# A change to a kernel

A Trainium2 kernel in Tile for eight cores. Each change is traced through the code before it is run; then its result is given, and at the end why.

## The inputs

From the reference program:

~~~python
kernel_name = 'mk_adaln_d1_jaxref_r8_7c9596'
~~~

The reference program's inputs, by name, type and shape, before any split over the cores:

~~~text
L0_attn_x: bfloat16 [4, 1024, 128]
L0_attn_W_q: bfloat16 [128, 128]
L0_attn_W_k: bfloat16 [128, 128]
L0_attn_W_v: bfloat16 [128, 128]
L0_attn_W_o: bfloat16 [128, 128]
L0_attn_gn_weight: bfloat16 [128]
L0_attn_gn_bias: bfloat16 [128]
L0_ffn_router_w: bfloat16 [8, 128]
L0_ffn_router_b: bfloat16 [8]
L0_ffn_w1: bfloat16 [8, 512, 128]
L0_ffn_b1: bfloat16 [8, 512]
L0_ffn_w2: bfloat16 [8, 128, 512]
L0_ffn_b2: bfloat16 [8, 128]
L0_ffn_ln_w: bfloat16 [128]
L0_ffn_ln_b: bfloat16 [128]
L0_c: bfloat16 [4, 128]
L0_wmod: bfloat16 [128, 768]
~~~

## The kernel

This version passes the check below. Parts that the changes do not touch are left out, as marked.

~~~python
import numpy as np
import ml_dtypes
import concourse.bass as bass
import concourse.tile as tile
from concourse import mybir
BF = mybir.dt.bfloat16
F32 = mybir.dt.float32
U32 = mybir.dt.uint32
ALU = mybir.AluOpType
ACT = mybir.ActivationFunctionType
ENG = mybir.EngineType
RG = [list(range(8))]
AX = ("core_a", "core_b", "hbm")
NH, DH, T = 16, 8, 512
def input_shard_spec():
    return {
        "L0_attn_x": (("core_a", "core_b"), "hbm", None),
        "L0_c": (("core_a", "core_b"), None),
        "L0_ffn_w1": (AX, None, None),
        "L0_ffn_w2": (AX, None, None),
    }
def _consts():
    gam = 1.0 - 2.0 ** (-5.0 - np.arange(NH, dtype=np.float64))
    gch = np.repeat(gam, DH)
    p = np.arange(128)
    i = np.arange(T)
    ident = np.eye(128)
    qtab = gch[:, None] ** i[None, :] / np.sqrt(DH)
# ... lines 29 to 31 left out
    bd = (p[:, None] // 8 == p[None, :] // 8).astype(float)
    hm = ((p // 8) % 4)[:, None] == np.arange(4)[None, :]
    iota8 = np.broadcast_to(np.arange(8.0), (128, 8))
    zf = np.eye(128)
    zf[0, :] = -1.0
    zf[:, 0] = 0.0
    sel = np.zeros((128, 8, 128))
    sel[np.arange(8), np.arange(8), 0] = 1.0
    ca = np.concatenate([ident, mask, bd, iota8], 1).astype(ml_dtypes.bfloat16)
    cb = np.concatenate([qtab, vtab.reshape(128, 512)], 1).astype(ml_dtypes.bfloat16)
    bdg = bd * (gch**T)[:, None]
    cf = np.concatenate([bd / 16.0, bdg, hm.astype(float)], 1).astype(np.float32)
    cc = np.concatenate([zf, sel.reshape(128, 1024)], 1).astype(ml_dtypes.bfloat16)
    return ca, cb, cf, cc
def kernel(tc: tile.TileContext, ins: dict, outs: list) -> None:
    with tc.manual_schedule(
        engines={ENG.PE, ENG.DVE, ENG.Activation, ENG.Pool, ENG.SP}
    ):
        _body(tc, ins, outs)
def _body(tc, ins, outs):
    from contextlib import ExitStack
    nc = tc.nc
    x = ins["L0_attn_x"]
    out = outs[0]
    tabs = _consts()
    ca_d, cb_d, cf_d, cz_d = (
        nc.inline_tensor(t, name=f"tabs_{i}") for i, t in enumerate(tabs)
    )
    V, S_, PE, G = nc.vector, nc.scalar, nc.tensor, nc.gpsimd
    XAX = mybir.AxisListType.X
    with ExitStack() as es:
        pool = es.enter_context(tc.sbuf_pool(name="sb", bufs=1))
        work = es.enter_context(tc.sbuf_pool(name="wk", bufs=4))
        ps = es.enter_context(tc.psum_pool(name="ps", bufs=1))
        def sb(shape, dt, name):
            return pool.tile(shape, dt, name=name)
        def bank(b, shape, dt, name):
            return ps.tile(shape, dt, name=name, tag=f"bank{b}", bufs=1)
        w_mine = sb([128, 2, 512], BF, "w_mine")
        w1_all = sb([128, 8, 512], BF, "w1_all")
        w2_all = sb([128, 8, 512], BF, "w2_all")
        sx_mine = sb([128, 8], F32, "sx_mine")
        sx_all = sb([128, 18, 8], F32, "sx_all")
        st_mine = sb([128, 2], F32, "st_mine")
        st_all = sb([128, 8, 2], F32, "st_all")
        o_mine = sb([128, 4, 128], BF, "o_mine")
        o_all = [sb([128, 8, 256], BF, f"o_all{h}") for h in range(2)]
        x_own = sb([128, 4, 128], BF, "x_own")
        w1n = sb([128, 4, 128], BF, "w1n")
        w2n = sb([128, 512], BF, "w2n")
        wn = sb([128, 4, 128], BF, "wn")
        cat = sb([128, 328], BF, "cat")
        cbt = sb([128, 1024], BF, "cbt")
        czt = sb([128, 1152], BF, "czt")
        cft = sb([128, 260], F32, "cft")
        rwn = sb([8, 128], BF, "rwn")
        c_col = sb([128, 1], BF, "c_col")
        gn_col = sb([128, 2], BF, "gn_col")
        wmod = sb([128, 768], BF, "wmod")
        b1n = sb([8, 512], BF, "b1n")
        b1p = sb([128, 4, 512], BF, "b1p")
        b2n = sb([8, 128], BF, "b2n")
        rb = sb([1, 8], BF, "rb")
        lnw = sb([128, 128], BF, "lnw")
        lnb = sb([128, 128], BF, "lnb")
        vz = sb([128, 4, 4, 128], BF, "vz")
        eps5 = sb([128, 1], F32, "eps5")
        eps12 = sb([128, 1], F32, "eps12")
        mhalf = sb([128, 2], F32, "mhalf")
        xn2 = sb([128, 4, 128], BF, "xn2")
        sink = sb([128, 1], F32, "sink")
        def col(ap):
            return ap.rearrange("o c -> c o")
        vpid = V.partition_id()
        pslot = V.snap((vpid & 6) + 9 - (vpid & 1) * 9)
        cc = es.enter_context(
            tc.collective(
                replica_groups=RG,
                shared_outs=[
                    w1_all[:], w2_all[:], sx_all[:, 0:8, :], st_all[:],
                    o_all[0][:], o_all[1][:],
                ],
                sems=6,
            )
        )
        es.enter_context(nc.allow_non_contiguous_dma(reason="columns of 128"))
        sync = nc.sync
        sync.dma_start(out=x_own[:], in_=x[0].rearrange("(p n) c -> p n c", n=4))
# ... lines 120 to 132 stand in the diff
        G.dma_start(out=gn_col[:, 1:2], in_=col(ins["L0_attn_gn_bias"][None, :]))
# ... lines 134 to 152 stand in the diff
        qtab, vtab = cbt[:, 0:512], cbt[:, 512:1024]
        gavg, bdg, hm = cft[:, 0:128], cft[:, 128:256], cft[:, 256:260]
# ... lines 155 to 167 stand in the diff
        sc_rep = sb([128, 2, 128], BF, "sc_rep")
        st1 = sb([128, 4, 6], F32, "st1")
# ... lines 170 to 175 stand in the diff
        V.bn_stats(st1[:, 3, :], x_own[:, 3, :])
        V.tensor_tensor(scf[:], th[:], c_col[:], ALU.mult)
        for n in range(2):
            V.bn_aggr(mv1[:, n, :], st1[:, n, :])
        V.tensor_copy(sc[:, 0:1], scf[:])
# ... lines 181 to 224 stand in the diff
            V.tensor_scalar(
                xn[:, n, :], x_own[:, n, :], mv1[:, n, 0:1], rs1[:, n : n + 1],
# ... lines 227 to 258 stand in the diff
            return bass.AP(
                tensor=zv.tensor, offset=zv.offset, ap=[list(zv.ap[0])] + mr + [[1, 8]]
            )
        for t in range(4):
            V.tensor_tensor(
                vz_view(t, 0, 128, "mr"),
                v_ps[:, t, :].rearrange("p (r m e) -> p m r e", r=4, m=4),
                vtab[:, t * 128 : (t + 1) * 128].rearrange(
                    "p (r m e) -> p m r e", r=4, m=4
# ... lines 268 to 273 stand in the diff
        def scores(tp, r, b):
            sp = bank(b, [128, 512], F32, f"sc{tp}{r}")
            sc_ps[tp, r] = sp
            return sp
        def score_mm(tp, rs):
            for w in range(2):
                for r in rs:
                    for s in range(2):
                        c = 4 * tp + 2 * w + s
                        PE.matmul(
                            sc_ps[tp, r][64 * s : 64 * s + 64, w * 256 : w * 256 + 256],
                            lhsT=kT[32 * r : 32 * r + 32, c * 64 : c * 64 + 64],
                            rhs=qm[32 * r : 32 * r + 32, c, :, :],
                            start=True, stop=True,
                        )
        def score_copy(tp, r):
            S_.copy(Ar[:, 4 * tp + r, :], sc_ps[tp, r][:])
        def score_mask(tp, r, direct=False):
            src = sc_ps[tp, r][:] if direct else Ar[:, 4 * tp + r, :]
            V.tensor_tensor(
                A[r][:, 2 * tp : 2 * tp + 2].rearrange("p w m i -> p (w m) i"),
                src.rearrange("p (w i) -> p w i", i=64),
                mask[:, None, :].to_broadcast([128, 8, 64]),
                ALU.mult,
            )
# ... lines 299 to 307 stand in the diff
                sts[c // 4][:, c % 4, :], lhsT=ktok[0:p1, t, :],
                rhs=vz_view(t, 0, p1, "rm"), start=start, stop=True,
                skip_group_check=True,
            )
        def states(c):
            for t in range(c // 2):
                st_mm(c, t, 128, c == 4 and t == 0)
            if c % 2:
# ... lines 316 to 322 stand in the diff
        )
        inc_x = cc.remote_dma_broadcast_einops(
# ... lines 325 to 364 stand in the diff
                yt, u = y[t // 2, s], t % 2
                c = 2 * t + s
                cs = slice(c * 64, c * 64 + 64)
                if c > 0:
                    PE.matmul(
                        yt[:, u, :], lhsT=S[:, c, :], rhs=qT[:, cs],
                        start=(u == 0), stop=False, skip_group_check=True,
                    )
                for m in range(4):
                    for r in range(4):
                        PE.matmul(
                            yt[32 * r : 32 * r + 32, u, :],
                            lhsT=vz[64 * s : 64 * s + 64, t, m, 32 * r : 32 * r + 32],
# ... lines 378 to 396 stand in the diff
            values(2 * a + 1)
            for s in range(2):
                PE.matmul(
                    y[a, s][:], lhsT=Sp[:], rhs=qv[:, a, s], start=False, stop=True,
                    skip_group_check=True,
                )
# ... lines 403 to 408 stand in the diff
            ALU.mult, ALU.add,
        )
# ... lines 411 to 480 stand in the diff
                rhs=st_all[:, bass.ds(pbase + k, 1), :].rearrange("p o f -> p (o f)"),
                start=(k == 0), stop=(k == 1),
            )
        gm = sb([128, 1], F32, "gm")
        nv = sb([128, 1], F32, "nv")
        rsg = sb([128, 1], F32, "rsg")
        V.tensor_copy(gm[:], gs[:, 0:1])
        V.scalar_tensor_tensor(nv[:], gm[:], gm[:], gs[:, 1:2], ALU.mult, ALU.subtract)
        S_.activation(rsg[:], nv[:], ACT.Sqrt, bias=eps5[:], scale=-1.0)
# ... lines 490 to 496 stand in the diff
                start=True, stop=False, skip_group_check=True,
            )
            PE.matmul(
# ... lines 500 to 516 stand in the diff
        h2T = sb([128, 4, 128], BF, "h2T")
        x2b = sb([128, 4, 128], F32, "x2b")
        def ln2_stats(h):
            hs = slice(2 * h, 2 * h + 2)
            for n in (2 * h, 2 * h + 1):
                V.bn_stats(st3[:, n, :], x2[h][:, n % 2, :])
            for n in (2 * h, 2 * h + 1):
                V.bn_aggr(mv3[:, n, :], st3[:, n, :])
            S_.activation(rs3[:, hs], mv3[:, hs, 1], ACT.Sqrt, bias=eps5[:])
# ... lines 526 to 532 stand in the diff
                    rs3[:, n : n + 1], ALU.subtract, ALU.mult,
                )
                PE.transpose(x2t[:, n % 2, :], xn2[:, n, :], ident)
            S_.copy(x2b[:, hs, :], x2[h][:])
            V.tensor_copy(h2T[:, hs, :], x2t[:])
# ... lines 538 to 553 stand in the diff
                        u[:, j, :], lhsT=wf[:, e, f * 128 : (f + 1) * 128],
                        rhs=h2T[:, 2 * h : 2 * h + 2, :], start=True, stop=True,
                    )
                S_.activation(g[:, 2 * k : 2 * k + 2, :], u[:], ACT.Gelu)
            return g
        vb = {}
# ... lines 560 to 566 stand in the diff
                        v[:], lhsT=g[:, f, w * 128 : (w + 1) * 128],
                        rhs=w2_all[:, e, f * 128 : (f + 1) * 128],
                        start=(f == 0), stop=(f == 3),
                    )
        def combine(i):
            h, e = order[i]
            for w in range(2):
                n = 2 * h + w
                if e == 0:
                    V.tensor_scalar(
                        acc[:, n, :], vb[i, w][:], cw[:, n, 0:1], None, ALU.mult
                    )
                else:
                    V.scalar_tensor_tensor(
                        acc[:, n, :], vb[i, w][:], cw[:, n, e : e + 1], acc[:, n, :],
                        ALU.mult, ALU.add,
                    )
        gs_ = [layer1(0)]
        ln2_apply(1)
# ... lines 586 to 592 stand in the diff
            )
        gs_.append(layer1(1))
# ... lines 595 to 608 stand in the diff
        for k in range(2):
            V.tensor_tensor(
# ... lines 611 to 636 stand in the diff
                    i_ps[:, w, :], lhsT=h2T[:, n, :], rhs=rrf[:, 0:128],
                    start=True, stop=False,
                )
                PE.matmul(
                    i_ps[:, w, :], lhsT=cwT[:, n * 128 : (n + 1) * 128], rhs=b2n[:],
# ... lines 642 to 647 stand in the diff
        z = sb([128, 4, 128], F32, "z")
        def finish_half(h):
            hs = slice(2 * h, 2 * h + 2)
            for n in (2 * h, 2 * h + 1):
                V.bn_stats(st4[:, n, :], acc[:, n, :])
            for n in (2 * h, 2 * h + 1):
                V.bn_aggr(mv4[:, n, :], st4[:, n, :])
            if h == 0:
                G.tensor_scalar(rs4[:, hs], mv4[:, hs, 1], 1e-12, None, ALU.add)
                G.tensor_tensor(rs4[:, hs], rs4[:, hs], mhalf[:], ALU.pow)
            else:
                S_.activation(rs4[:, hs], mv4[:, hs, 1], ACT.Sqrt, bias=eps12[:])
            for n in (2 * h, 2 * h + 1):
                V.scalar_tensor_tensor(
                    z[:, n, :], acc[:, n, :], mv4[:, n, 0:1], lwg[:],
                    ALU.subtract, ALU.mult,
                )
            if h == 1:
                V.reciprocal(rs4[:, hs], rs4[:, hs])
        def send_half(h):
            hs = slice(2 * h, 2 * h + 2)
            for n in (2 * h, 2 * h + 1):
                V.scalar_tensor_tensor(
                    o_mine[:, n, :], z[:, n, :], rs4[:, n : n + 1], x2b[:, n, :],
                    ALU.mult, ALU.add,
                )
            return cc.remote_dma_broadcast_einops(
                o_all[h][:], o_mine[:, hs, :].rearrange("p n c -> p (n c)"),
                remote_sem=cc.sems[4 + h], repeat="R p f -> S p R f",
            )
        def store_half(h, inc):
            cc.wait_inc(cc.sems[4 + h], inc, acquire=[o_all[h][:]])
            dst = out[:, :, :].flatten().rearrange(
                "(r p h f) -> p r h f", r=8, p=128, h=2
            )
            sync.dma_start(out=dst[:, :, h, :], in_=o_all[h][:])
# ... lines 684 to 703 stand in the diff
        store_half(1, inc1)
~~~

## The check

Each version is built for the chip and then run in the instruction-level simulator with its race detector on. The run must end, and the outputs must be finite and agree with the reference within bounds. A version can fail by a data race, a semaphore race, a deadlock, NaN or inf, wrong values, a read of memory that it has not written, or a refusal by the build. The simulator fills memory that was never written with NaN and refuses most reads of bytes that still belong to an earlier tile. Tile gives a tile its slot at its first write; tiles of one tag take their slots in the order in which the code first writes them, while other ready work may be reordered; a deadlock over slots is found when the kernel is built. The race detector takes semaphore waits and drains, with what follows from them, as order. Queue order serves between TensorE's matmuls and transposes, except in the row-tile case below; on another engine it does not order a compute instruction's write after an earlier compute instruction's read, whatever the distance. It also counts as data races, when nothing orders them, two engines on one PSUM bank and 32-partition quadrant, reads included; two matmuls from different row tiles of one tiling mode into one bank and quadrant; and two Pool instructions in which different Q7 cores both read or both write the same 16 partitions, the cores being counted from each operand's start partition. A wait on an engine's compute instruction covers its earlier compute instructions. Most reads of SBUF or PSUM bytes last written under another tensor's name are refused, padding included.

## Change 1, to the kernel above

~~~diff
--- before.py
+++ after.py
@@ -120,13 +120,13 @@
         nc.scalar.dma_start(out=c_col[:], in_=col(ins["L0_c"][:, :]))
         sync.dma_start(out=cat[:], in_=ca_d[:, :])
         sync.dma_start(out=wmod[:], in_=ins["L0_wmod"][:, :])
+        sync.dma_start(out=wn[:, 2, :], in_=ins["L0_attn_W_v"][:, :])
+        sync.dma_start(out=wn[:, 1, :], in_=ins["L0_attn_W_k"][:, :])
         sync.dma_start(out=wn[:, 0, :], in_=ins["L0_attn_W_q"][:, :])
         sync.dma_start(
-            out=w1n[:], in_=ins["L0_ffn_w1"][0].rearrange("(f p) h -> p f h", f=4)
-        )
-        sync.dma_start(out=wn[:, 2, :], in_=ins["L0_attn_W_v"][:, :])
-        sync.dma_start(out=w2n[:], in_=ins["L0_ffn_w2"][0])
-        G.dma_start(out=wn[:, 1, :], in_=ins["L0_attn_W_k"][:, :])
+            out=w1n[:], in_=ins["L0_ffn_w1"][0].rearrange("(p f) h -> p f h", f=4)
+        )
+        G.dma_start(out=w2n[:], in_=ins["L0_ffn_w2"][0])
         G.dma_start(out=wn[:, 3, :], in_=ins["L0_attn_W_o"][:, :])
         G.dma_start(out=rwn[:], in_=ins["L0_ffn_router_w"][:, :])
         G.dma_start(out=gn_col[:, 0:1], in_=col(ins["L0_attn_gn_weight"][None, :]))
@@ -134,19 +134,18 @@
         sync.dma_start(out=cbt[:], in_=cb_d[:, :])
         sync.dma_start(out=cft[:], in_=cf_d[:, :])
         sync.dma_start(out=czt[:], in_=cz_d[:, :])
-        G.memset(b1p[:], 0.0)
         sync.dma_start(out=b1n[:], in_=ins["L0_ffn_b1"][:, :])
         sync.dma_start(
-            out=b1p[0:1, :, :],
-            in_=ins["L0_ffn_b1"].rearrange("(e two) f -> two e f", two=2)[0:1, :, :],
+            out=lnw[:], in_=ins["L0_ffn_ln_w"][None, :].broadcast_to([128, 128])
+        )
+        sync.dma_start(
+            out=lnb[:], in_=ins["L0_ffn_ln_b"][None, :].broadcast_to([128, 128])
         )
         sync.dma_start(out=b2n[:], in_=ins["L0_ffn_b2"][:, :])
         sync.dma_start(out=rb[:], in_=ins["L0_ffn_router_b"][None, :])
+        G.memset(b1p[:], 0.0)
         sync.dma_start(
-            out=lnw[:], in_=ins["L0_ffn_ln_w"][None, :].broadcast_to([128, 128])
-        )
-        sync.dma_start(
-            out=lnb[:], in_=ins["L0_ffn_ln_b"][None, :].broadcast_to([128, 128])
+            out=b1p[0:1, :, :], in_=ins["L0_ffn_b1"][None, 4:8, :]
         )
         ident, mask = cat[:, 0:128], cat[:, 128:192]
         bd, iota8 = cat[:, 192:320], cat[:, 320:328]
@@ -155,13 +154,18 @@
         zf = czt[:, 0:128]
         def sel(e, k=8):
             return czt[0:k, 128 + 128 * e : 256 + 128 * e]
+        wz = sb([128, 512], BF, "wz")
+        V.memset(wz[:], 0.0)
+        V.memset(eps5[:], 1e-5)
+        V.memset(sink[:], 0.0)
         V.memset(vz[:], 0.0)
         V.memset(sx_all[:, 8:18, :], 0.0)
-        V.memset(eps5[:], 1e-5)
         V.memset(eps12[:], 1e-12)
         V.memset(mhalf[:], -0.5)
         V.memset(xn2[:, :, 0:1], 1.0)
-        V.memset(sink[:], 0.0)
+        warm = bank(6, [128, 512], F32, "warm")
+        for _ in range(6):
+            PE.matmul(warm[:], lhsT=wz[:, 0:128], rhs=wz[:], start=True, stop=True)
         th = sb([128, 1], F32, "th")
         scf = sb([128, 1], F32, "scf")
         sc = sb([128, 2], BF, "sc")
@@ -170,6 +174,7 @@
         mv1 = sb([128, 4, 2], F32, "mv1")
         rs1 = sb([128, 4], F32, "rs1")
         S_.activation(th[:], c_col[:], ACT.Tanh, scale=0.5)
+        S_.activation(sink[:], sink[:], ACT.Sqrt)
         for n in range(3):
             V.bn_stats(st1[:, n, :], x_own[:, n, :])
         V.tensor_scalar(th[:], th[:], 0.5, 0.5, ALU.mult, ALU.add)
@@ -181,44 +186,27 @@
         for n in range(2, 4):
             V.bn_aggr(mv1[:, n, :], st1[:, n, :])
         V.tensor_tensor(sc[:, 1:2], scf[:], sc[:, 0:1], ALU.subtract)
+        S_.activation(rs1[:], mv1[:, :, 1], ACT.Sqrt, bias=eps5[:])
         G.tensor_copy(sc_rep[:], sc[:, :, None].to_broadcast([128, 2, 128]))
         mod_ps = bank(1, [128, 4], F32, "mod_ps")
         modc = sb([128, 4], F32, "modc")
         sa, ca1, sbm, cb1 = (modc[:, k : k + 1] for k in range(4))
-        wt_ps = bank(0, [128, 512], BF, "wt_ps")
+        wt_ps = bank(0, [128, 384], BF, "wt_ps")
         w1_ps = bank(2, [128, 512], BF, "w1_ps")
-        w2_ps = bank(3, [128, 512], BF, "w2_ps")
         wT = sb([128, 384], BF, "wT")
-        def wt(k):
-            PE.transpose(wt_ps[:, k * 128 : (k + 1) * 128], wn[:, k, :], ident)
         def mod_col(n, k):
             for j in range(2):
                 PE.matmul(
                     mod_ps[:, n : n + 1], lhsT=wmod[:, k * 128 : (k + 1) * 128],
                     rhs=sc[:, j : j + 1], start=(j == 0), stop=(j == 1),
                 )
-        wt(0)
-        for f in range(4):
-            PE.transpose(w1_ps[:, f * 128 : (f + 1) * 128], w1n[:, f, :], ident)
-        wt(2)
-        wt(1)
         for n, k in enumerate((0, 1, 3, 4)):
             mod_col(n, k)
-        for f in range(4):
-            PE.transpose(
-                w2_ps[:, f * 128 : (f + 1) * 128], w2n[:, f * 128 : (f + 1) * 128], ident
-            )
+        for k in (2, 1, 0):
+            PE.transpose(wt_ps[:, k * 128 : (k + 1) * 128], wn[:, k, :], ident)
         xn = sb([128, 4, 128], BF, "xn")
         hT = sb([128, 512], BF, "hT")
         hTv = hT[:].rearrange("c (p n) -> c n p", n=4)
-        S_.copy(w_mine[:, 0, :], w1_ps[:])
-        inc_w1 = cc.remote_dma_broadcast_einops(
-            w1_all[:], w_mine[:, 0, :], remote_sem=cc.sems[0], repeat="R p f -> S p R f"
-        )
-        S_.activation(rs1[:], mv1[:, :, 1], ACT.Sqrt, bias=eps5[:])
-        S_.copy(wT[:], wt_ps[:, 0:384])
-        V.tensor_copy(modc[:], mod_ps[:])
-        V.tensor_scalar(modc[:, 1:4:2], modc[:, 1:4:2], 1.0, None, ALU.add)
         V.reciprocal(rs1[:], rs1[:])
         xt = [bank(4 + h, [128, 2, 128], BF, f"xt{h}") for h in range(2)]
         for n in range(4):
@@ -227,32 +215,56 @@
                 ALU.subtract, ALU.mult,
             )
             PE.transpose(xt[n // 2][:, n % 2, :], xn[:, n, :], ident)
+            if n == 0:
+                V.tensor_copy(modc[:], mod_ps[:])
+            if n == 1:
+                V.tensor_scalar(modc[:, 1:4:2], modc[:, 1:4:2], 1.0, None, ALU.add)
+        S_.copy(wT[:], wt_ps[:])
         S_.activation(hTv[:, 0:2, :], xt[0][:], ACT.Identity, bias=sa, scale=ca1)
         V.tensor_scalar(hTv[:, 2:4, :], xt[1][:], ca1, sa, ALU.mult, ALU.add)
-        S_.copy(w_mine[:, 1, :], w2_ps[:])
+        for f in range(4):
+            PE.transpose(w1_ps[:, f * 128 : (f + 1) * 128], w1n[:, f, :], ident)
+        S_.copy(w_mine[:, 0, :], w1_ps[:])
+        inc_w1 = cc.remote_dma_broadcast_einops(
+            w1_all[:], w_mine[:, 0, :], remote_sem=cc.sems[0], repeat="R p f -> S p R f"
+        )
         q_ps = bank(0, [128, 512], F32, "q_ps")
         kT_ps = bank(4, [128, 512], F32, "kT_ps")
         v_ps = bank(6, [128, 4, 128], F32, "v_ps")
         k_ps = bank(7, [128, 4, 128], F32, "k_ps")
-        PE.matmul(q_ps[:], lhsT=wT[:, 0:128], rhs=hT[:], start=True, stop=True)
-        PE.matmul(kT_ps[:], lhsT=wT[:, 128:256], rhs=hT[:], start=True, stop=True)
         for dst, o in ((v_ps, 256), (k_ps, 128)):
             for t in range(4):
                 PE.matmul(
                     dst[:, t, :], lhsT=hT[:, t * 128 : (t + 1) * 128],
                     rhs=wT[:, o : o + 128], start=True, stop=True,
                 )
+        PE.matmul(q_ps[:], lhsT=wT[:, 0:128], rhs=hT[:], start=True, stop=True)
+        PE.matmul(kT_ps[:], lhsT=wT[:, 128:256], rhs=hT[:], start=True, stop=True)
+        g_ps = bank(1, [128, 256], F32, "g_ps")
+        for n, k in enumerate((2, 5)):
+            for j in range(2):
+                PE.matmul(
+                    g_ps[:, n * 128 : (n + 1) * 128], lhsT=sc_rep[:, j, :],
+                    rhs=wmod[:, k * 128 : (k + 1) * 128], start=(j == 0), stop=(j == 1),
+                )
+        o_ps = bank(5, [128, 136], BF, "o_ps")
+        PE.transpose(o_ps[:, 0:128], wn[:, 3, :], ident)
+        PE.transpose(o_ps[:, 128:136], rwn[:], ident[0:8, 0:8])
+        w2_ps = bank(3, [128, 512], BF, "w2_ps")
+        for f in range(4):
+            PE.transpose(w2_ps[:, f * 128 : (f + 1) * 128], w2n[:, f::4], ident)
         qT = sb([128, 512], BF, "qT")
         kT = sb([128, 512], BF, "kT")
         ktok = sb([128, 4, 128], BF, "ktok")
+        gsb = sb([128, 256], F32, "gsb")
+        owr = sb([128, 136], BF, "owr")
+        M = sb([128, 128], BF, "M")
         qm = sb([128, 8, 4, 64], BF, "qm")
         qTv = qT[:].rearrange("p (c i) -> p c i", i=64)
-        V.tensor_tensor(qT[:], q_ps[:], qtab, ALU.mult)
+        S_.copy(ktok[:], k_ps[:])
+        S_.copy(gsb[:], g_ps[:])
         S_.copy(kT[:], kT_ps[:])
-        for m in range(3):
-            V.tensor_scalar(qm[:, :, m, :], qTv, hm[:, m : m + 1], None, ALU.mult)
-        S_.mul(qm[:, :, 3, :], qTv, hm[:, 3:4])
-        S_.copy(ktok[:], k_ps[:])
+        S_.copy(owr[:], o_ps[:])
         def vz_view(t, p0, p1, order):
             zv = vz[p0:p1, t, :, :].rearrange("p m f -> p (m f)")
             mr = [[136, 4], [32, 4]] if order == "mr" else [[32, 4], [136, 4]]
@@ -268,6 +280,22 @@
                 ),
                 ALU.mult,
             )
+        V.tensor_tensor(qT[:], q_ps[:], qtab, ALU.mult)
+        S_.mul(qm[:, :, 3, :], qTv, hm[:, 3:4])
+        S_.copy(w_mine[:, 1, :], w2_ps[:])
+        for m in range(3):
+            V.tensor_scalar(qm[:, :, m, :], qTv, hm[:, m : m + 1], None, ALU.mult)
+        gab = sb([128, 256], F32, "gab")
+        gsg = sb([128, 256], F32, "gsg")
+        ga, gb = gab[:, 0:128], gab[:, 128:256]
+        wo = sb([128, 128], BF, "wo")
+        wog = sb([128, 128], BF, "wog")
+        gnf = sb([128, 2], F32, "gnf")
+        gnb_rep = sb([128, 128], BF, "gnb_rep")
+        G.tensor_copy(gnf[:], gn_col[:])
+        G.tensor_copy(gnb_rep[:], gn_col[:, 1:2].to_broadcast([128, 128]))
+        G.tensor_scalar(gsg[:], gsb[:], 0.25, -0.25, ALU.max, ALU.add)
+        G.tensor_scalar(gab[:], gsb[:], -0.25, None, ALU.min)
         A = [sb([128, 4, 4, 64], BF, f"a{r}") for r in range(4)]
         Ar = sb([128, 8, 512], BF, "Ar")
         sc_ps = {}
@@ -299,9 +327,6 @@
         S = sb([128, 8, 128], BF, "S")
         Sr = sb([128, 8, 128], BF, "Sr")
         stm = sb([128, 128], F32, "stm")
-        for r, b in zip(range(4), (2, 3, 5, 1)):
-            scores(0, r, b)
-        score_mm(0, range(4))
         sts = [bank(6, [128, 4, 128], F32, "stA"), bank(7, [128, 4, 128], F32, "stB")]
         def st_mm(c, t, p1, start):
             PE.matmul(
@@ -316,7 +341,8 @@
                 st_mm(c, c // 2, 64, False)
         for t in range(4):
             st_mm(0, t, 128, t == 0)
-        score_mask(0, 0, direct=True)
+        for c in range(1, 4):
+            states(c)
         V.tensor_tensor(stm[:], sts[0][:, 0, :], bdg, ALU.mult)
         V.tensor_reduce(
             sx_mine[:], stm[:].rearrange("p (h e) -> p e h", e=8), XAX, ALU.add
@@ -325,40 +351,79 @@
             sx_all[:, 0:8, :], sx_mine[:], remote_sem=cc.sems[1],
             repeat="R p f -> S p R f",
         )
+        G.tensor_tensor(gab[:], gab[:], gsg[:], ALU.add)
+        G.tensor_scalar(gsg[:], gsb[:], 0.0, 0.5, ALU.is_ge, ALU.mult)
+        G.tensor_tensor(gab[:], gab[:], gsg[:], ALU.add)
+        G.tensor_tensor(wo[:], owr[:, 0:128], ga, ALU.mult)
+        G.tensor_scalar(wog[:], wo[:], gnf[:, 0:1], None, ALU.mult)
         inc_w2 = cc.remote_dma_broadcast_einops(
             w2_all[:], w_mine[:, 1, :], remote_sem=cc.sems[2], repeat="R p f -> S p R f"
         )
+        for r, b in zip(range(4), (2, 1, 5, 3)):
+            scores(0, r, b)
+        score_mm(0, (0, 1, 2, 3))
+        S_.copy(Sr[:, 1:4, :], sts[0][:, 1:4, :])
+        score_mask(0, 0, direct=True)
         for r in range(1, 4):
             score_copy(0, r)
+        for c in range(4, 8):
+            states(c)
         scores(1, 0, 0)
         scores(1, 1, 4)
-        for c in range(1, 4):
-            states(c)
         score_mm(1, (0, 1))
-        for c in range(4, 8):
-            states(c)
         scores(1, 2, 2)
-        scores(1, 3, 3)
+        scores(1, 3, 1)
         score_mm(1, (2, 3))
-        S_.copy(Sr[:, 1:4, :], sts[0][:, 1:4, :])
         score_copy(1, 0)
-        score_copy(1, 1)
         S_.copy(Sr[:, 4:8, :], sts[1][:])
-        score_copy(1, 2)
         for r in range(1, 4):
-            score_mask(0, r)
+            score_copy(1, r)
+        score_mask(0, 1)
         V.tensor_tensor(
             S[:, 1:4, :], Sr[:, 1:4, :], bd[:, None, :].to_broadcast([128, 3, 128]),
             ALU.mult,
         )
+        score_mask(0, 2)
+        score_mask(0, 3)
+        Sp = sb([128, 128], BF, "Sp")
         score_mask(1, 0)
-        score_mask(1, 1)
+        cc.wait_inc(cc.sems[1], inc_x, acquire=[sx_all[:, 0:8, :]])
+        V.tensor_tensor(
+            Sp[:].rearrange("p (h e) -> p h e", e=8),
+            bd.rearrange("p (h e) -> p h e", e=8),
+            sx_all[:, bass.ds(pslot, 1), :].to_broadcast([128, 16, 8]),
+            ALU.mult,
+        )
         V.tensor_tensor(
             S[:, 4:8, :], Sr[:, 4:8, :], bd[:, None, :].to_broadcast([128, 4, 128]),
             ALU.mult,
         )
-        score_mask(1, 3, direct=True)
-        score_mask(1, 2)
+        for r in range(1, 4):
+            score_mask(1, r)
+        S_.mul(M[:], zf, cb1)
+        S_.copy(M[:, 0:1], sbm)
+        wf = sb([128, 8, 512], BF, "wf")
+        fb = {}
+        def fold_mm(e, b):
+            u = bank(b, [128, 512], F32, f"fold{e}")
+            fb[e] = u
+            PE.matmul(u[:], lhsT=M[:], rhs=w1_all[:, e, :], start=True, stop=e >= 4)
+            if e < 4:
+                PE.matmul(
+                    u[:].rearrange("p (f q) -> p f q", f=4), lhsT=sel(e),
+                    rhs=b1n[:].rearrange("e (q f) -> e f q", f=4),
+                    start=False, stop=True,
+                )
+        def fold_out(e):
+            if e < 4:
+                S_.copy(wf[:, e, :], fb[e][:])
+            else:
+                V.tensor_tensor(
+                    wf[:, e, :].rearrange("p (f q) -> p f q", f=4),
+                    fb[e][:].rearrange("p (f q) -> p f q", f=4),
+                    b1p[:, e - 4, :].rearrange("p (q f) -> p f q", f=4),
+                    ALU.add,
+                )
         y = {}
         def values(t):
             for s in range(2):
@@ -378,19 +443,11 @@
                             rhs=A[r][64 * s : 64 * s + 64, t, m, :],
                             start=(c == 0 and m == 0), stop=False, skip_group_check=True,
                         )
-        Sp = sb([128, 128], BF, "Sp")
-        cc.wait_inc(cc.sems[1], inc_x, acquire=[sx_all[:, 0:8, :]])
-        V.tensor_tensor(
-            Sp[:].rearrange("p (h e) -> p h e", e=8),
-            bd.rearrange("p (h e) -> p h e", e=8),
-            sx_all[:, bass.ds(pslot, 1), :].to_broadcast([128, 16, 8]),
-            ALU.mult,
-        )
         qv = qT[:].rearrange("p (a t s i) -> p a s t i", a=2, s=2, i=64)
         st2 = sb([128, 4, 6], F32, "st2")
         yT = sb([128, 512], BF, "yT")
         yTv = yT[:].rearrange("p (a t s i) -> p a s t i", a=2, s=2, i=64)
-        for a, bs in enumerate(((5, 1), (6, 7))):
+        for a, bs in enumerate(((5, 3), (6, 7))):
             for s in range(2):
                 y[a, s] = bank(bs[s], [128, 2, 64], F32, f"y{a}{s}")
             values(2 * a)
@@ -403,6 +460,12 @@
             for s in range(2):
                 V.bn_stats(st2[:, 2 * a + s, :], y[a, s][:].rearrange("p t i -> p (t i)"))
                 S_.copy(yTv[:, a, s], y[a, s][:])
+            if a == 0:
+                cc.wait_inc(cc.sems[0], inc_w1, acquire=[w1_all[:]])
+                fold_mm(0, 0)
+                fold_mm(1, 4)
+                tpid = PE.partition_id()
+                pbase = PE.snap(tpid & 6)
         V.bn_aggr(st_mine[:], st2[:].rearrange("p s f -> p (s f)"))
         V.scalar_tensor_tensor(
             st_mine[:, 1:2], st_mine[:, 0:1], st_mine[:, 0:1], st_mine[:, 1:2],
@@ -411,70 +474,16 @@
         inc_s = cc.remote_dma_broadcast_einops(
             st_all[:], st_mine[:], remote_sem=cc.sems[3], repeat="R p f -> S p R f"
         )
-        tpid = PE.partition_id()
-        pbase = PE.snap(tpid & 6)
-        M = sb([128, 128], BF, "M")
-        S_.mul(M[:], zf, cb1)
-        S_.copy(M[:, 0:1], sbm)
-        wf = sb([128, 8, 512], BF, "wf")
-        fb = {}
-        cc.wait_inc(cc.sems[0], inc_w1, acquire=[w1_all[:]])
-        def fold_mm(e, b):
-            u = bank(b, [128, 512], F32, f"fold{e}")
-            fb[e] = u
-            PE.matmul(u[:], lhsT=M[:], rhs=w1_all[:, e, :], start=True, stop=e % 2 == 0)
-            if e % 2:
-                PE.matmul(u[:], lhsT=sel(e), rhs=b1n[:], start=False, stop=True)
-        def fold_out(e):
-            if e % 2:
-                S_.copy(wf[:, e, :], fb[e][:])
-            else:
-                V.tensor_tensor(wf[:, e, :], fb[e][:], b1p[:, e // 2, :], ALU.add)
-        g_ps = bank(5, [128, 256], F32, "g_ps")
-        for n, k in enumerate((2, 5)):
-            for j in range(2):
-                PE.matmul(
-                    g_ps[:, n * 128 : (n + 1) * 128], lhsT=sc_rep[:, j, :],
-                    rhs=wmod[:, k * 128 : (k + 1) * 128], start=(j == 0), stop=(j == 1),
-                )
-        o_ps = bank(1, [128, 136], BF, "o_ps")
-        PE.transpose(o_ps[:, 0:128], wn[:, 3, :], ident)
-        PE.transpose(o_ps[:, 128:136], rwn[:], ident[0:8, 0:8])
-        gab = sb([128, 256], F32, "gab")
-        gsg = sb([128, 256], F32, "gsg")
-        V.tensor_scalar(gsg[:], g_ps[:], 0.0, 2.0, ALU.is_ge, ALU.mult)
-        V.tensor_scalar(gab[:], g_ps[:], -1.0, 0.25, ALU.mult, ALU.max)
-        V.tensor_tensor(gab[:], gab[:], g_ps[:], ALU.max)
-        V.scalar_tensor_tensor(gab[:], gsg[:], -1.0, gab[:], ALU.add, ALU.mult)
-        ga, gb = gab[:, 0:128], gab[:, 128:256]
-        wo = sb([128, 128], BF, "wo")
-        wog = sb([128, 128], BF, "wog")
-        gnf = sb([128, 2], F32, "gnf")
-        gnb_rep = sb([128, 128], BF, "gnb_rep")
-        rwT = sb([128, 8], BF, "rwT")
-        V.tensor_tensor(wo[:], o_ps[:, 0:128], ga, ALU.mult)
-        S_.copy(rwT[:], o_ps[:, 128:136])
-        G.tensor_copy(gnf[:], gn_col[:])
-        G.tensor_copy(gnb_rep[:], gn_col[:, 1:2].to_broadcast([128, 128]))
-        G.tensor_scalar(wog[:], wo[:], gnf[:, 0:1], None, ALU.mult)
+        fold_out(0)
+        fold_out(1)
         lwg = sb([128, 128], F32, "lwg")
         lbg = sb([128, 128], F32, "lbg")
         G.tensor_tensor(lwg[:], lnw[:], gb, ALU.mult)
         G.tensor_tensor(lbg[:], lnb[:], gb, ALU.mult)
-        rr_ps = bank(7, [128, 136], F32, "rr_ps")
-        PE.matmul(rr_ps[:, 0:128], lhsT=M[:], rhs=ident, start=True, stop=True)
-        PE.matmul(rr_ps[:, 128:136], lhsT=M[:], rhs=rwT[:], start=True, stop=False)
-        PE.matmul(rr_ps[:, 128:136], lhsT=sel(0, 1), rhs=rb[:], start=False, stop=True)
-        rrf = sb([128, 136], BF, "rrf")
-        S_.copy(rrf[:], rr_ps[:])
-        for e, b in ((0, 2), (1, 3), (2, 0), (3, 4)):
-            fold_mm(e, b)
-        fold_out(0)
-        fold_out(1)
+        fold_mm(2, 2)
         fold_out(2)
-        fold_out(3)
         cc.wait_inc(cc.sems[3], inc_s, acquire=[st_all[:]])
-        gs = bank(1, [128, 2], F32, "gs")
+        gs = bank(5, [128, 2], F32, "gs")
         for k in range(2):
             PE.matmul(
                 gs[:], lhsT=gavg,
@@ -490,7 +499,7 @@
         V.reciprocal(rsg[:], rsg[:])
         ynT = sb([128, 512], BF, "ynT")
         V.tensor_scalar(ynT[:], yT[:], gm[:], rsg[:], ALU.subtract, ALU.mult)
-        x2 = [bank(6 - h, [128, 2, 128], F32, f"x2_{h}") for h in range(2)]
+        x2 = [bank(6 + h, [128, 2, 128], F32, f"x2_{h}") for h in range(2)]
         for h in range(2):
             PE.matmul(
                 x2[h][:], lhsT=ident, rhs=x_own[:, 2 * h : 2 * h + 2, :],
@@ -500,17 +509,18 @@
                 x2[h][:], lhsT=gnb_rep[:], rhs=wo[:, None, :].to_broadcast([128, 2, 128]),
                 start=False, stop=False, skip_group_check=True,
             )
-        fold_mm(4, 2)
-        fold_mm(5, 3)
+        rr_ps = bank(3, [128, 136], F32, "rr_ps")
+        PE.matmul(rr_ps[:, 0:128], lhsT=M[:], rhs=ident, start=True, stop=True)
+        PE.matmul(rr_ps[:, 128:136], lhsT=M[:], rhs=owr[:, 128:136], start=True, stop=False)
+        PE.matmul(rr_ps[:, 128:136], lhsT=sel(0, 1), rhs=rb[:], start=False, stop=True)
         for n in range(4):
             PE.matmul(
                 x2[n // 2][:, n % 2, :], lhsT=ynT[:, n::4], rhs=wog[:],
                 start=False, stop=True, skip_group_check=True,
             )
-        fold_mm(6, 0)
-        fold_mm(7, 4)
-        fold_out(4)
-        fold_out(5)
+        rrf = sb([128, 136], BF, "rrf")
+        S_.copy(rrf[:], rr_ps[:])
+        fold_mm(3, 1)
         st3 = sb([128, 4, 6], F32, "st3")
         mv3 = sb([128, 4, 2], F32, "mv3")
         rs3 = sb([128, 4], F32, "rs3")
@@ -526,7 +536,7 @@
         def ln2_apply(h):
             hs = slice(2 * h, 2 * h + 2)
             V.reciprocal(rs3[:, hs], rs3[:, hs])
-            x2t = bank((1, 7)[h], [128, 2, 128], BF, f"x2t{h}")
+            x2t = bank((5, 3)[h], [128, 2, 128], BF, f"x2t{h}")
             for n in (2 * h, 2 * h + 1):
                 V.tensor_scalar(
                     xn2[:, n, 1:128], x2[h][:, n % 2, 1:128], mv3[:, n, 0:1],
@@ -538,16 +548,19 @@
         ln2_stats(0)
         ln2_stats(1)
         S_.activation(sink[:], sink[:], ACT.Gelu)
+        fold_out(3)
         ln2_apply(0)
         acc = sb([128, 4, 128], F32, "acc")
         cw = sb([128, 4, 8], F32, "cw")
-        ubanks = [(2, 3), (5, 6), (0, 4)]
+        ring = (0, 4, 2, 1, 6)
+        vbank = (5, 7)
+        MISC = 3
         order = [(h, e) for h in range(2) for e in range(8)]
         def layer1(i):
             h, e = order[i]
             g = work.tile([128, 4, 256], BF, name="g", tag="g")
             for k in range(2):
-                u = bank(ubanks[i % 3][k], [128, 2, 256], F32, f"u{h}_{e}_{k}")
+                u = bank(ring[(2 * i + k) % 5], [128, 2, 256], F32, f"u{h}_{e}_{k}")
                 for j in range(2):
                     f = 2 * k + j
                     PE.matmul(
@@ -560,7 +573,7 @@
         def layer2(i, g):
             h, e = order[i]
             for w in range(2):
-                v = bank((1, 7)[w], [128, 128], F32, f"v{h}_{e}_{w}")
+                v = bank(vbank[w], [128, 128], F32, f"v{h}_{e}_{w}")
                 vb[i, w] = v
                 for f in range(4):
                     PE.matmul(
@@ -586,7 +599,7 @@
         G.tensor_tensor(
             x2b[:], x2b[:], lbg[:, None, :].to_broadcast([128, 4, 128]), ALU.add
         )
-        lg = bank(1, [128, 4, 8], F32, "lg")
+        lg = bank(MISC, [128, 4, 8], F32, "lg")
         for n in range(4):
             PE.matmul(
                 lg[:, n, :], lhsT=h2T[:, n, :], rhs=rrf[:, 128:136], start=True, stop=True
@@ -595,14 +608,15 @@
         top = sb([128, 4, 8], F32, "top")
         tix = sb([128, 4, 8], U32, "tix")
         tif = sb([128, 4, 2], F32, "tif")
-        dl = sb([128, 4], F32, "dl")
-        wtop = sb([128, 4, 2], F32, "wtop")
+        dl = sb([128, 4, 1], F32, "dl")
         eq = sb([128, 2, 4, 8], F32, "eq")
+        em = sb([128, 4, 8], F32, "em")
+        ed = sb([128, 4, 8], F32, "ed")
         cwb = sb([128, 4, 8], BF, "cwb")
         for n in range(4):
             V.max(top[:, n, :], lg[:, n, :])
-        V.tensor_tensor(dl[:], top[:, :, 0], top[:, :, 1], ALU.subtract)
-        S_.activation(wtop[:, :, 0], dl[:], ACT.Tanh, scale=0.5)
+        V.tensor_tensor(dl[:], top[:, :, 0:1], top[:, :, 1:2], ALU.subtract)
+        S_.activation(dl[:], dl[:], ACT.Tanh, scale=0.5)
         for n in range(4):
             V.max_index(tix[:, n, :], top[:, n, :], lg[:, n, :])
         V.tensor_copy(tif[:], tix[:, :, 0:2])
@@ -611,26 +625,21 @@
                 eq[:, k, :, :], iota8[:, None, :].to_broadcast([128, 4, 8]),
                 tif[:, :, k : k + 1].to_broadcast([128, 4, 8]), ALU.is_equal,
             )
-        V.tensor_scalar(wtop[:, :, 1], wtop[:, :, 0], -0.5, 0.5, ALU.mult, ALU.add)
-        V.tensor_scalar(wtop[:, :, 0], wtop[:, :, 0], 0.5, 0.5, ALU.mult, ALU.add)
-        for k in range(2):
-            V.tensor_tensor(
-                eq[:, k, :, :], eq[:, k, :, :],
-                wtop[:, :, k : k + 1].to_broadcast([128, 4, 8]), ALU.mult,
-            )
-        V.tensor_tensor(cw[:], eq[:, 0], eq[:, 1], ALU.add)
+        V.tensor_tensor(ed[:], eq[:, 0], eq[:, 1], ALU.subtract)
+        V.tensor_tensor(em[:], eq[:, 0], eq[:, 1], ALU.add)
+        V.tensor_scalar(em[:], em[:], 0.5, None, ALU.mult)
+        V.tensor_tensor(ed[:], ed[:], dl[:].to_broadcast([128, 4, 8]), ALU.mult)
+        V.scalar_tensor_tensor(cw[:], ed[:], 0.5, em[:], ALU.mult, ALU.add)
         V.tensor_copy(cwb[:], cw[:])
-        fold_out(6)
-        fold_out(7)
-        gs_.append(layer1(2))
         cc.wait_inc(cc.sems[2], inc_w2, acquire=[w2_all[:]])
         cwT = sb([8, 512], BF, "cwT")
-        cwT_ps = bank(7, [8, 512], BF, "cwT_ps")
-        for n in range(4):
-            PE.transpose(cwT_ps[:, n * 128 : (n + 1) * 128], cwb[:, n, :], ident)
-        V.tensor_copy(cwT[:], cwT_ps[:])
+        def cw_transpose():
+            cwT_ps = bank(MISC, [8, 512], BF, "cwT_ps")
+            for n in range(4):
+                PE.transpose(cwT_ps[:, n * 128 : (n + 1) * 128], cwb[:, n, :], ident)
+            V.tensor_copy(cwT[:], cwT_ps[:])
         def residual(h):
-            i_ps = bank(1, [128, 2, 128], F32, f"i_ps{h}")
+            i_ps = bank(MISC, [128, 2, 128], F32, f"i_ps{h}")
             for w in range(2):
                 n = 2 * h + w
                 PE.matmul(
@@ -642,6 +651,11 @@
                     start=False, stop=True,
                 )
             return i_ps
+        def add_residual(h, i_ps):
+            V.tensor_tensor(
+                acc[:, 2 * h : 2 * h + 2, :], acc[:, 2 * h : 2 * h + 2, :], i_ps[:],
+                ALU.add,
+            )
         st4 = sb([128, 4, 6], F32, "st4")
         mv4 = sb([128, 4, 2], F32, "mv4")
         rs4 = sb([128, 4], F32, "rs4")
@@ -684,20 +698,23 @@
         inc0 = None
         for i in range(16):
             h, e = order[i]
-            if (h, e) in ((0, 2), (1, 2)):
+            layer2(i, gs_[i])
+            if i < 4:
+                fold_mm(4 + i, MISC)
+                fold_out(4 + i)
+            if i == 4:
+                cw_transpose()
+            if i in (6, 9):
                 i_ps = residual(h)
-                V.tensor_tensor(
-                    acc[:, 2 * h : 2 * h + 2, :], acc[:, 2 * h : 2 * h + 2, :], i_ps[:],
-                    ALU.add,
-                )
-            layer2(i, gs_[i])
             combine(i)
+            if i in (6, 9):
+                add_residual(h, i_ps)
             if i == 7:
                 finish_half(0)
             if i == 9:
                 inc0 = send_half(0)
-            if i + 3 < 16:
-                gs_.append(layer1(i + 3))
+            if i + 2 < 16:
+                gs_.append(layer1(i + 2))
         finish_half(1)
         inc1 = send_half(1)
         store_half(0, inc0)
~~~

### Trace

1. Inventory, in diff order.
- Loads: wn[1], wn[2] on sync, w2n on Pool, w1n as "(p f)"; lnw/lnb reordered; b1p takes experts 4..7.
- Setup: new wz, six warm matmuls in bank 6, an early Sqrt on sink.
- Front: rs1 earlier; w1 transposes and send after hT; wt_ps 384 wide; modc inside the xn loop.
- Projections: v, k, q, kT; then g_ps (bank 1), o_ps (5), w2_ps (3) with `w2n[:, f::4]`; copies gsb, owr.
- vz before qT; gate arithmetic moves to Pool.
- Scores and states: banks (2,1,5,3), then 0,4,2,1; states 1..3 earlier.
- Sp, M and fold definitions earlier; y in (5,3),(6,7); w1 wait and folds 0,1 after a=0.
- Tail: gs bank 5, x2 banks 6,7, rr_ps 3, x2t 5,3, ring (0,4,2,1,6), v in (5,7), MISC 3, new cw formula, folds 4..7 and the residual inside the loop, lookahead 2.

2. Does the hidden-unit permutation close on both sides? With "(p f)", w1n[p,f] is row 4p+f, so w1 column f*128+p is hidden unit 4p+f. `w2n[:, f::4]` transposed puts unit 4p+f on partition p of chunk f. layer1 emits g chunk f from `wf[:, e, f * 128 : (f + 1) * 128]`, and layer2 pairs it with w2 chunk f. Bias: `b1n[:].rearrange("e (q f) -> e f q", f=4)` gives b1[4q+f] at (f,q), and b1p uses the same rearrangement. All four agree.

3. Which experts get which bias? fold_mm adds sel(e)·b1n for e<4, with stop=False on the first matmul and True on the second. For e=4..7 stop is True at once and fold_out adds `b1p[:, e - 4, :]`. The DMA fills `b1p[0:1, :, :]` from rows 4:8, shape [1,4,512], after the Pool memset. Partition 0 alone carries the bias, matching xn2 column 0 = 1. Every expert gets its bias once.

4. Gate formula on Pool: max(g,.25)-.25 + min(g,-.25) + .5·(g>=0). g=1: .75-.25+.5=1. g=.1: 0-.25+.5=.25. g=-.1: 0-.25+0=-.25. g=-1: 0-1+0=-1. The removed code, sign times max(|g|,.25), gives the same four. Pool operands gsb, owr, gsg, gab are SBUF; g_ps and o_ps are evacuated by ScalarE, so the Trainium skill's ban on GpSimd touching PSUM is kept. All operands start at partition 0, so each Q7 core stays on its own sixteen.

5. Routing: cw = .5·t·(eq0-eq1) + .5·(eq0+eq1), so the first expert gets .5+.5t and the second .5-.5t, as before. dl is [128,4,1] and broadcasts to [128,4,8]. Equal.

6. Can a bank's next tile be first written before a reader of its old tile stands in the code? In order:
- 0: wt_ps (wT copy), q_ps (qT), sc10 (score_copy), fold0 (fold_out), u.
- 1: mod_ps (modc), g_ps (gsb), sc01, sc13, fold3 (out before ln2_apply(0)), u of layer1(1).
- 2: w1_ps, sc00 (direct mask), sc12, fold2, u.
- 3: w2_ps, sc03, y01, rr_ps (rrf), x2t1, lg, folds 4..7, cwT_ps, i_ps0, i_ps1.
- 4: xt0, kT_ps, sc11, fold1, u.
- 5: xt1, o_ps (owr), sc02, y00, gs, x2t0, v.
- 6: warm, v_ps, stA, y10, x2_0, u.
- 7: k_ps, stB, y11, x2_1, v.
Each last reader precedes the next first write in the code.

7. Do engine queues wait on one another in a ring? PE score_mm(1,(2,3)) in bank 2 needs the DVE direct mask of sc00, whose DVE predecessors qm, stm and the reduce need only states 0..3, issued on PE earlier. Bank 1 needs score_copy(0,1), behind the ACT copy of Sr, which needs states 1..3 and DVE's stm, an earlier read of the same bank. ACT `S_.mul(qm[:, :, 3, :]...)` needs qT on DVE, behind the vz products, which need v_ps. PE's w2 transposes come before scores and need only w2n, ident and bank 3. The chain descends everywhere.

8. Does the earlier stA order create a read/read clash? stm (DVE, column 0) and the Sr copy (ACT, columns 1..3) now both read bank 6 with no write between. The bank tracker serialises any same-bank pair of two engines within a tensor, reads included; bn_stats and S_.copy on one y tile take the same form. Accumulation: `start` is true only at c=0,t=0 in bank 6 and c=4,t=0 in bank 7. The skill says a first_mm clears a bank's bits once, and later columns then overwrite. States 1..3 after c=0 fit this.

9. Different row tiles in one bank: each r has its own bank in both score rounds; reuse (bank 2 from r=0 to r=2, bank 1 from r=1 to r=3) passes through a reader and a slot release. In fold banks both matmuls begin at partition 0.

10. Collectives: sends in order w1, x, w2, s, halves; waits in order sems[1], [0], [3], [2], then 4, 5. Each semaphore has one broadcast. The PE stall on w1 after a=0 depends on remote w1 sends, whose data, w_mine[0], is produced before scores. sx_mine likewise depends on no remote data, so likely no ring crosses cores.

11. Loop trips. Before: layer1(0) banks 0,4; layer1(1) banks 2,1. i=0: layer2(0), fold 4, combine, layer1(2) banks 6,0. i=2: fold 6; layer1(4) reads wf[4], written at i=0. i=3: fold 7; layer1(7), at i=5, comes later. i=4 makes cwT, used at i=6. Tag g holds 4 slots and at most three tiles are live: layer1(4) takes the slot of g0, read at i=0. i=9 has h=1; residual follows combine(9), acc columns 2:4 exist since i=8, and finish_half(0) at i=7 follows the i=6 residual. i=13 issues layer1(15); i=14 and 15 issue none. v banks 5,7 are rewritten only after the combine written before them.

12. First-write checks: sink and eps5 are memset before the early Sqrt and rs1; mv1 is complete for all four n before rs1; modc is complete by n=1, before the hTv activation. owr, gsb, em, ed, wz are all written before their reads. M uses czt and modc, both earlier. `rwT`, `wtop` and `ubanks` have no printed user left. New SBUF is a few KiB per partition.

13. Forecast: no fault follows from the printed lines. The riskiest new access is the pair of stA reads by DVE and ACT, closed by same-bank serialisation; the next is bank 3's long chain, closed by each reader standing ahead of the next write. A pass is expected.

Verdict before the run: it passes the check (chance of passing: 85 in 100).

### Result

The version passed the check.

## Why change 1 passed

A near version read memory that it had not written, or went out of bounds:

~~~text
concourse.bass_interp.WorkerFailure: Worker process crashed during simulation: 1 (exit code 1), 2 (exit code 1), 3 (exit code 1), 4 (exit code 1), 5 (exit code 1), 6 (exit code 1), 7 (exit code 1), 8 (exit code 1)
Worker 1 raised RuntimeError: Attempt to read data for sbuf tensor qT_273 (id: 52) accessed memory that's uninitialized
(The other workers' errors are in this exception's `raised`, and on stderr.)
~~~

From that version to this one:

~~~diff
--- before.py
+++ after.py
@@ -266,6 +266,4 @@
         S_.copy(kT[:], kT_ps[:])
         S_.copy(owr[:], o_ps[:])
-        S_.mul(qm[:, :, 3, :], qTv, hm[:, 3:4])
-        S_.copy(w_mine[:, 1, :], w2_ps[:])
         def vz_view(t, p0, p1, order):
             zv = vz[p0:p1, t, :, :].rearrange("p m f -> p (m f)")
@@ -284,4 +282,6 @@
             )
         V.tensor_tensor(qT[:], q_ps[:], qtab, ALU.mult)
+        S_.mul(qm[:, :, 3, :], qTv, hm[:, 3:4])
+        S_.copy(w_mine[:, 1, :], w2_ps[:])
         for m in range(3):
             V.tensor_scalar(qm[:, :, m, :], qTv, hm[:, m : m + 1], None, ALU.mult)
~~~

The place most easily broken is `qT`. Hunk 6 removes its write and the `S_.mul` that read it from where they stood, and hunk 7 sets both down after the `vz` loop. `qTv` is only a view of `qT`; the one write of those bytes is `V.tensor_tensor(qT[:], q_ps[:], qtab, ALU.mult)`. Every reader stands after it: `S_.mul(qm[:, :, 3, :], qTv, hm[:, 3:4])`, the three `V.tensor_scalar` products, and later `values` and `qv`.

The rule comes from the code's order and Tile's dependency tracking: a reader waits for writes already traced when it is issued. A write written later gives the earlier reader nothing to wait for.

The near version differs only in placing `S_.mul` and the `w_mine` copy after `S_.copy(owr[:], o_ps[:])`, before the `vz` loop and the `qT` write. Its message names `qT_273` as uninitialized. It names no instruction, but of the two moved lines only `S_.mul` reads `qT`; the other reads `w2_ps`, already transposed. On this version the tracked read-after-write makes ACT wait for DVE, with `qT` behind the `vz` products.

On a chip. No chip run of this version is shown, and a pass in the simulator leaves that open.

The trace in hindsight. The forecast was right, but the deciding order got only a passing line: step 7, "needs qT on DVE, behind the vz products", asked as a deadlock question. Step 12's first-write list omits `qT`, and step 13 ranks the stA reads as riskiest. False: step 11, "residual follows combine(9)"; `i_ps = residual(h)` stands before `combine(i)`, and only `add_residual(h, i_ps)` follows. This is harmless, since `residual` does not touch `acc`. The other recounted numbers hold. The pass settles the stA reads, bank 3's chain and the queue-ring doubt for the simulator only.

To carry over. When a change moves a producer and its consumers on different engines past other work, check for each moved read, through its view names, that the write of those bytes still stands earlier in the code.
